# A change to a kernel

A Trainium2 kernel in raw Bass. Each change is traced through the code before it is run; then its result is given, and at the end why.

## The inputs

From the reference program:

~~~python
kernel_name = 'mk_adj_preln_d2_adj_r2_1d5219'
_drawn_inputs = setup_inputs
def setup_inputs(seed: int=0):
    np.random.seed(seed)
    _w = jnp.asarray
    def _rec_inputs():
        import jax
        import jax.numpy as jnp
        _gk = jax.random.key(seed)
        x = -0.0002928 + 1 * jax.random.normal(jax.random.fold_in(_gk, 1), (2048, 256), jnp.float32)
        _a = jax.random.bernoulli(jax.random.fold_in(_gk, 2), 0.0078125, (2048, 2048))
        _a = jnp.logical_or(_a, jnp.swapaxes(_a, -1, -2))
        _a = jnp.logical_or(_a, jnp.eye(2048, dtype=bool))
        _af = _a.astype(jnp.float32)
        _af = _af * jax.random.uniform(jax.random.fold_in(_gk, 3), (2048, 2048), jnp.float32, 0.05, 1000000000.0)
        adj = _af
        return (x, adj)
    x, adj = _rec_inputs()
    def _L0_gnn_setup():
        import jax, jax.numpy as jnp
        import numpy as np
        N_HEADS = 4
        N_HIDDEN = 256
        SLOPE = 0.01
        NEG = -1000000000.0
        key = jax.random.key(seed)
        k1, k2, k3, k4 = jax.random.split(key, 4)
        N, F_IN = (4096, 256)
        h = jax.random.normal(k1, (N, F_IN), dtype=jnp.float32)
        W = jax.random.normal(k2, (F_IN, N_HIDDEN * N_HEADS), dtype=jnp.float32) * 0.05
        a = jax.random.normal(k3, (N_HEADS, 2 * N_HIDDEN, 1), dtype=jnp.float32) * 0.05
        adj_mat = jnp.where(jax.random.uniform(k4, (N, N)) < 0.01, 0.0, NEG).astype(jnp.float32)
        return {'h': h, 'adj_mat': adj_mat, 'W': W, 'a': a}
    _L0_gnn_all = _L0_gnn_setup()
    _L0_gnn_in = {k: v for k, v in _L0_gnn_all.items() if k in ('W', 'a')}
    del _L0_gnn_all
    def _L1_gnn_setup():
        import jax, jax.numpy as jnp
        import numpy as np
        N = 4096
        F_IN = 256
        F_OUT = 256
        DENSITY = 0.01
        key = jax.random.key(seed)
        k_x, k_adj, k_w, k_b = jax.random.split(key, 4)
        input_features = jax.random.normal(k_x, (N, F_IN), dtype=jnp.float32)
        adj = (jax.random.uniform(k_adj, (N, N)) < DENSITY).astype(jnp.float32)
        idx = jnp.arange(N)
        adj = adj.at[idx, idx].set(1.0)
        W = jax.random.normal(k_w, (F_IN, F_OUT), dtype=jnp.float32) / np.sqrt(F_IN)
        b = jax.random.normal(k_b, (F_OUT,), dtype=jnp.float32) * 0.01
        return {'input_features': input_features, 'adj': adj, 'W': W, 'b': b}
    _L1_gnn_all = _L1_gnn_setup()
    _L1_gnn_in = {k: v for k, v in _L1_gnn_all.items() if k in ('W', 'b')}
    del _L1_gnn_all
    return {'x': x, 'adj': adj, 'L0_gnn_W': _L0_gnn_in['W'], 'L0_gnn_a': _L0_gnn_in['a'], 'L1_gnn_W': _L1_gnn_in['W'], 'L1_gnn_b': _L1_gnn_in['b']}
def setup_inputs(seed=0):
    import zlib
    import numpy as np
    out = dict(_drawn_inputs(seed))
    spreads = {}
    factors = {'L1_gnn_b': 6.897}
    for name, (base, spread) in spreads.items():
        noise = np.random.default_rng([zlib.crc32(name.encode()), seed]).standard_normal(out[name].shape)
        drawn = base * np.exp(spread * noise) if base else spread * noise
        out[name] = jnp.asarray(drawn.astype(out[name].dtype))
    for name, factor in factors.items():
        out[name] = (out[name] * factor).astype(out[name].dtype)
    return out
~~~

## The kernel

This version passes the check below. Parts that the changes do not touch are left out, as marked.

~~~python
from contextlib import ExitStack
import concourse.bass as bass
from concourse import mybir
P = 128
N = 2048
F = 256
HEADS = 4
NB = N // P
FK = F // P
UNITS = NB * HEADS
CH = NB // 2
BUFS = 4
BANK = 512
SLOPE = 0.01
EPS = 1e-5
P_SCALE = 2.0 ** 15
H_SCALE = 2.0 ** 11
W_SCALE = 2.0 ** 15
HT_SCALE = 2.0 ** -19
OUT_SCALE = 1.0 / (HEADS * P_SCALE * H_SCALE * W_SCALE * HT_SCALE)
def gnn_kernel(nc, x, adj, w0, a0, w1, b1, out):
# ... lines 22 to 24 left out
    bf16 = mybir.dt.bfloat16
    u16 = mybir.dt.uint16
# ... lines 27 to 36 stand in the diff
        return t.rearrange("(c p t) f -> p c t f", p=P, t=2)
    ctx = ExitStack()
    with ctx:
        where = {"": (nc.sbuf_base + 31) // 32 * 32}
        def size(shape, dt):
            n = 1
            for s in shape[1:]:
# ... lines 44 to 51 left out
        def alias(name, shape, dt, over, skip=0):
            return nc.alloc_sbuf_tensor_at(name, shape, dt, offset=where[over] + skip)
        D = place("dst_rows", [P, HEADS, N], fp32)
        AT = place("mask_t", [P, NB, CH, P, 2], u8)
        H = place("h_w_split", [P, HEADS, NB, 2 * F], fp16)
# ... lines 57 to 60 left out
        TA = place("probs_hi_t", [P, 2, NB, P], fp16)
        TB = place("probs_lo_t", [P, 2, NB, P], fp16)
# ... lines 63 to 66 left out
        DP = place("dst_pieces", [P, BANK], bf16)
        ident = place("ident", [P, P], fp32)
        src = place("src_bias", [P, UNITS], fp32)
        SEL = place("pick_rows", [P, HEADS], bf16)
# ... lines 71 to 77 left out
        out_scale = column(1)
# ... lines 79 to 81 left out
        late1, late2 = column(1), column(1)
        w_scale = column(1)
        MRL = alias("mask_rows_last", [P, N], u8, "adj_rows", 3 * N)
        def mask_slot(b):
            return AT[:, bass.ds(b, 1), :, :, :].rearrange("p b c i t -> p (b c i t)")
        HT1 = alias("h1_t", [P, FK, P], fp32, "x1_norm")
# ... lines 88 to 103 stand in the diff
        o += 4 * NB
        RS = alias("x_rstd", [P, NB], fp32, "x1_norm", o)
        o += 4 * NB
        MB = alias("x_bias", [P, NB], fp32, "x1_norm", o)
        o += 4 * NB
        WM = alias("w_max", [P, 8], fp32, "x1_norm", o)
        o += 4 * 8
        ST = alias("x_stats", [P, NB, 6], fp32, "x1")
        HIN = alias("hidden_in", [P, CH, 2, F], fp32, "adj_rows")
        HO = alias("hidden_split", [P, NB, 2 * F], f32r, "dst_rows")
        X1R = alias("x1_in", [P, CH, 2, F], fp32, "h_w_split")
        MC = alias("mask_columns", [P, BUFS, NB, P], f32r, "probs_hi")
        OH = alias("out_half", [P, BUFS, F], fp32, "h_w_split", 4 * NB * F)
        OX = alias("out_half_x1", [P, BUFS, F], fp32, "h_w_split", 4 * NB * F + 4 * BUFS * F)
        OUT = alias("out_rows", [P, 2, F], fp32, "h_w_split", 4 * NB * F + 8 * BUFS * F)
        deg = alias("deg", [P, NB], fp32, "h_w_split", 4 * NB * F + 10 * BUFS * F)
        rdeg = alias("rdeg", [P, NB], fp32, "h_w_split", 4 * NB * F + 10 * BUFS * F + 4 * NB)
# ... lines 121 to 132 stand in the diff
        x_in = [sem(f"x_in{g}") for g in range(4)]
        w0_in, a0_in, w1_in, b1_in = sem("w0_in"), sem("a0_in"), sem("w1_in"), sem("b1_in")
        adj_in, xres_in = [sem("adj_in0"), sem("adj_in1")], sem("xres_in")
# ... lines 136 to 157 stand in the diff
        probs_ready = sem("probs_ready")
        rsum_ready, rinv_ready = sem("rsum_ready"), sem("rinv_ready")
# ... lines 160 to 174 left out
        deg_ready, rdeg_ready, out_ready = sem("deg_ready"), sem("rdeg_ready"), sem("out_ready")
# ... lines 176 to 178 left out
        GROUPS = 2 * NB
# ... lines 180 to 183 left out
        def block_loop(eng, body, first=4, last=2):
            for ib in range(first):
                body(ib, ib % 2)
            with eng.Fori(first // 2, (NB - last) // 2) as pair:
                for parity in range(2):
                    body(2 * pair + parity, parity)
            for ib in range(NB - last, NB):
                body(ib, ib % 2)
        def final(ib):
            return isinstance(ib, int) and ib == NB - 1
        def logits_of(h, parity):
            return E[:, h, :] if h < HEADS - 1 else ADJ[:, parity, :]
# ... lines 196 to 206 stand in the diff
            def passed(b):
                if not isinstance(b, int):
# ... lines 209 to 224 left out
            def load_adj(ib, parity):
                if isinstance(ib, int) and ib == 1:
                    sp.wait_ge(pieces_ready, 1)
# ... lines 228 to 245 left out
            def transpose_mask(b):
# ... lines 247 to 251 left out
                last = isinstance(b, int) and b == NB - 1
                rows = MRL[:, :] if last else mask_slot(b + 1)
                sp.dma_start_transpose(mask_slot(b).bitcast(u16).rearrange("p (c i) -> p c i", c=CH),
                                       rows.bitcast(u16)).then_inc(mask_in, 16)
# ... lines 256 to 259 left out
            def slot(ib, h, parity):
# ... lines 261 to 271 left out
                if h == 1 and not (isinstance(ib, int) and ib + 2 >= NB):
# ... lines 273 to 277 left out
                    sp.wait_ge(mask_in, 16 * NB)
                    load_hidden(0)
# ... lines 280 to 298 stand in the diff
            transpose_hi(1, 1)
            transpose_lo(1, 1)
# ... lines 301 to 314 left out
            def store(c, t):
                sp.wait_ge(out_ready, 2 * c + t + 1)
                passed(c)
                rows = paired(out)[:, bass.ds(c, 1), t, :].rearrange("p b f -> p (b f)")
                sp.dma_start(rows, OUT[:, t, :]).then_inc(out_stored[t], 16)
# ... lines 320 to 325 left out
        def _(pool):
            nc.gpsimd.memset(ident[:, :], 0.0).then_inc(zeroed, 1)
            nc.gpsimd.memset(power[:, :], -0.5).then_inc(power_ready, 1)
# ... lines 329 to 335 stand in the diff
                pool.wait_ge(x_var_ready, g + 1)
                nc.gpsimd.tensor_scalar(VE[:, c], MV[:, c, 1], EPS, None, ALU.add).then_inc(x_veps_ready, 1)
                pool.wait_ge(x_veps_ready, g + 1)
                nc.gpsimd.tensor_tensor(RS[:, c], VE[:, c], power[:, :], ALU.pow).then_inc(x_rstd_ready, 1)
            def rstd_of(b):
                pool.wait_ge(mv_ready, b + 1)
                pool.sem_inc(passed_pool, 1)
                nc.gpsimd.tensor_scalar(veps[:, :], mv[:, 1:2], EPS, None, ALU.add).then_inc(veps_ready, 1)
# ... lines 344 to 349 left out
            def half_x1(c, t, j):
# ... lines 351 to 357 left out
                nc.gpsimd.tensor_tensor(OX[:, j, :], OH[:, j, :], res, ALU.add).then_inc(half_x1_ready, 1)
# ... lines 359 to 364 left out
            for j in range(BUFS):
                if j == 2:
                    pool.wait_ge(x1_in[1], 16)
# ... lines 368 to 436 stand in the diff
                act.wait_ge(logits_ready, u + 1)
                if past(u, HEADS):
                    act.wait_ge(rinv_ready, u - HEADS + 1)
                nc.scalar.activation(rows, rows, ACT.Exp, scale=-1.0,
                                     bias=nmax[:, h:h + 1], accum_out=rsum[:, h:h + 1]).then_inc(probs_ready, 1)
# ... lines 442 to 447 left out
            def h1_relu(b):
                act.wait_ge(h1_transposed, b + 1)
                nc.scalar.activation(HT1[:, :, :], PH.rearrange("p (k c) -> p k c", k=FK),
                                     ACT.Relu).then_inc(h1_ready, 1)
# ... lines 452 to 467 left out
            def cast(c, t, j):
# ... lines 469 to 479 left out
                for half in range(2):
                    rows = AT[:, bass.ds(2 * c + half, 1), :, t::2, :].rearrange("p b c m s -> p (b c) s m")
                    last = nc.scalar.activation(
                        MC[:, j, :, half * P // 2:(half + 1) * P // 2].rearrange("p (c s) m -> p c s m", s=2),
                        rows, ACT.Copy)
                last.then_inc(cast_ready, 1)
            def hidden_high(n):
                lo, hi = PARTS[n]
# ... lines 488 to 519 stand in the diff
                    slot(ib, h, parity)
            block_loop(act, body)
# ... lines 522 to 527 left out
            def out_half(q, j):
# ... lines 529 to 534 left out
                nc.scalar.activation(OH[:, j, :], AC[j][:, F:2 * F], ACT.Copy,
                                     scale=rdeg[:, bass.ds(q, 1)]).then_inc(out_half_ready, 1)
# ... lines 537 to 542 left out
                    cast(2 * quad + 2 + j // 2, j % 2, j)
            for j in range(BUFS):
# ... lines 545 to 558 stand in the diff
                    for k in range(FK):
                        c = (b * FK + k) * P
# ... lines 561 to 602 stand in the diff
            def seed(u, h):
                pe.wait_ge(relu_ready, u + 1)
                for c in range(4):
                    rows = slice(32 * c, 32 * c + 3 * HEADS)
                    last = nc.tensor.matmul(R[:, BANK * c:BANK * (c + 1)],
                                            SEL[rows, h:h + 1].to_broadcast([3 * HEADS, P]), DP[rows, :],
                                            start=False, stop=True, skip_group_check=True)
                last.then_inc(seeded, 1)
            def multiply(u, k, ib, h, parity):
# ... lines 612 to 615 left out
                for b in range(NB):
                    if b == NB // 2 and has(u + 4):
                        seed(u + 4, h)
                    last = nc.tensor.matmul(ACC[parity][:, :], TA[:, e, b, :], H[:, h, b, :],
                                            start=(h == 0 and b == 0), stop=False)
                last.then_inc(hi_multiplied, 1)
            def multiply_low(k, h, parity):
                e = h % 2
                pe.wait_ge(lo_in[e], 16 * (k + 1))
                for b in range(NB):
                    last = nc.tensor.matmul(ACC[parity][:, F:2 * F], TB[:, e, b, :], H[:, h, b, 0:F],
                                            start=False, stop=(h == HEADS - 1 and b == NB - 1))
                last.then_inc(unit_multiplied, 1)
            def transpose_h1(b):
# ... lines 630 to 632 left out
                for k in range(FK):
                    last = nc.tensor.transpose(PH[:, k * P:(k + 1) * P], HN1[:, k * P:(k + 1) * P], ident[:, :])
                last.then_inc(h1_transposed, 1)
            def hidden(b):
# ... lines 637 to 639 left out
                for k in range(FK):
                    last = nc.tensor.matmul(PG, HT1[:, k, :], W1[:, k, :],
                                            start=(k == 0), stop=(k == FK - 1))
                last.then_inc(hid_summed, 1)
            def slot(ib, h, parity):
# ... lines 645 to 648 left out
                    hidden(ib - 2)
# ... lines 650 to 666 stand in the diff
                for h in range(HEADS):
                    slot(ib, h, parity)
            block_loop(pe, body)
            def aggregate(q, j, lo=0, hi=NB):
# ... lines 671 to 674 left out
                for b in range(lo, hi):
                    last = nc.tensor.matmul(AC[j], MC[:, j, b, :], HO[:, b, :],
                                            start=(b == 0), stop=(b == NB - 1))
                if hi == NB:
                    last.then_inc(out_summed, 1)
# ... lines 680 to 698 left out
        def _(vec):
            chain = [0]
            def link(ins):
                chain[0] += 1
                ins.then_inc(vec_step, 1)
                vec.wait_ge(vec_step, chain[0])
            def x_bias(g):
                c = slice(4 * g, 4 * g + 4)
# ... lines 707 to 712 stand in the diff
                if last:
                    vec.wait_ge(probs_lo_ready, UNITS - 4)
                if not isinstance(ib, int):
# ... lines 716 to 780 stand in the diff
                if h == 0:
# ... lines 782 to 789 left out
                nc.vector.tensor_tensor_reduce(out=logits_of(h, parity), in0=R[:, :], in1=ADJ[:, parity, :],
                                               scale=-1.0, scalar=3.0e38, op0=ALU.add, op1=ALU.min,
                                               accum_out=nmax[:, h:h + 1]).then_inc(logits_ready, 1)
            def low(v, k, h, parity):
# ... lines 794 to 796 left out
                nc.vector.scalar_tensor_tensor(PB[:, h % 2, :], logits_of(h, parity), rinv[:, h:h + 1],
                                               PA[:, h % 2, :], ALU.mult, ALU.subtract).then_inc(probs_lo_ready, 1)
            def row_inverse(u, h):
                vec.wait_ge(probs_ready, u + 1)
                if past(u, HEADS):
                    vec.wait_ge(probs_lo_ready, u - HEADS + 1)
                nc.vector.tensor_scalar(rsum[:, h:h + 1], rsum[:, h:h + 1], 1.0 / P_SCALE, None,
                                        ALU.mult).then_inc(rsum_ready, 1)
                vec.wait_ge(rsum_ready, u + 1)
                if not isinstance(u, int):
                    vec.sem_inc(passed_vec, 1)
                nc.vector.reciprocal(rinv[:, h:h + 1], rsum[:, h:h + 1]).then_inc(rinv_ready, 1)
            def x1_sum(b, parity):
                vec.wait_ge(xres_in, 16 * (b + 1))
                vec.wait_ge(unit_multiplied, 4 * b + 4)
                nc.vector.scalar_tensor_tensor(X1[:, :], ACC[parity][:, F:2 * F], out_scale[:, :], X1[:, :],
                                               ALU.mult, ALU.add).then_inc(x1_half_ready, 1)
# ... lines 814 to 816 left out
                nc.vector.scalar_tensor_tensor(X1[:, :], ACC[parity][:, 0:F], out_scale[:, :], X1[:, :],
                                               ALU.mult, ALU.add).then_inc(x1_ready, 1)
# ... lines 819 to 831 left out
            def hidden(b):
                vec.wait_ge(hid_summed, b + 1)
                nc.vector.tensor_tensor(HID[:, :], PG, B1[:, :], ALU.add).then_inc(hid_ready, 1)
# ... lines 835 to 859 left out
            def degree(q):
                if isinstance(q, int) and q == 0:
                    vec.wait_ge(mask_in, 16 * NB)
                    vec.wait_ge(unit_multiplied, UNITS - 2)
                c, t = (q // 2, q % 2) if isinstance(q, int) else q
# ... lines 865 to 871 stand in the diff
                nc.vector.reciprocal(rdeg[:, bass.ds(at, 1)], deg[:, bass.ds(at, 1)]).then_inc(rdeg_ready, 1)
            def hidden_low(n):
                lo, hi = PARTS[n]
                vec.wait_ge(hid_hi_ready, n + 1)
# ... lines 876 to 905 stand in the diff
                    slot(ib, h, parity)
# ... lines 907 to 914 left out
            def finish(c, t, j):
# ... lines 916 to 922 left out
                nc.vector.scalar_tensor_tensor(OUT[:, t, :], AC[j][:, 0:F], rdeg[:, bass.ds(q, 1)], OX[:, j, :],
                                               ALU.mult, ALU.add).then_inc(out_ready, 1)
# ... lines 925 to 949 left out
~~~

## The check

Each version is built for the chip and then run in the instruction-level simulator with its race detector on. The run must end, and the outputs must be finite and agree with the reference within bounds. A version can fail by a data race, a semaphore race, a deadlock, NaN or inf, wrong values, a read of memory that it has not written, or a refusal by the build. The simulator fills memory that was never written with NaN and refuses most reads of bytes that still belong to an earlier tile.

## Change 1, to the kernel above

~~~diff
--- before.py
+++ after.py
@@ -27,10 +27,10 @@
     u8 = mybir.dt.uint8
     ALU = mybir.AluOpType
     ACT = mybir.ActivationFunctionType
-    AX = mybir.AxisListType
+    AX0 = mybir.AxisListType
     x1_dram = nc.dram_tensor("x1_scratch", (N, F), fp32, kind="Internal").ap()
     hid_dram = nc.dram_tensor("hidden_scratch", (N, F), fp32, kind="Internal").ap()
-    dst_dram = nc.dram_tensor("dst_scratch", (3, HEADS, N), fp32, kind="Internal").ap()
+    dst_dram = nc.dram_tensor("dst_scratch", (HEADS, N), fp32, kind="Internal").ap()
     def blocks(t):
         return t.rearrange("(b p) f -> p b f", p=P)
     def paired(t):
@@ -88,16 +88,18 @@
         HID = alias("hidden", [P, F], fp32, "x1_norm")
         XA = alias("x_all", [P, NB, F], fp32, "logits")
         WR = alias("w0_raw", [P, FK, HEADS * F], fp32, "dst_rows", 4 * 2 * N)
-        AB = alias("a_rows", [P, HEADS, 2 * F], fp32, "dst_rows", 4 * 3 * N)
+        WT = alias("w0_t", [P, HEADS, FK, FK, P], fp32, "dst_rows", 4 * 3 * N)
+        WAX = alias("wa_spread", [P, FK, 4, P], fp32, "dst_rows", 4 * N)
         HT = alias("h_t", [P, FK, N], fp32, "probs_hi")
-        JUNK = alias("junk", [P, FK * 2 * HEADS, F], fp32, "probs_hi_t")
-        SD = alias("src_dst_rows", [2 * HEADS, N], fp32, "probs_hi_t")
+        SD = alias("src_dst_rows", [P, BANK], fp32, "probs_hi_t")
         DS = alias("dst_split", [P, BANK], fp32, "adj_rows", 4 * N)
         WS = alias("w0_split", [P, 2, FK, HEADS * F], fp16, "mask_t", 4 * N)
         HS = alias("h_split", [P, 2, FK, N], fp16, "mask_t", 8 * N)
         o = 0
-        WA = alias("wa", [P, FK, 2, HEADS], fp32, "x1_norm", o)
-        o += 4 * FK * 2 * HEADS
+        AX = alias("a_columns", [P, 4, HEADS, FK], fp32, "x1_norm", o)
+        o += 4 * 4 * HEADS * FK
+        AR = alias("a_rows", [2 * HEADS * FK, P], fp32, "x1_norm", o)
+        o += 4 * P
         MV = alias("x_mean_var", [P, NB, 2], fp32, "x1_norm", o)
         o += 4 * NB * 2
         VE = alias("x_var_eps", [P, NB], fp32, "x1_norm", o)
@@ -121,12 +123,15 @@
         def psum(name, cols):
             return ctx.enter_context(nc.psum_tensor(name, [P, cols], fp32))
         R = psum("ps_relu", N)
-        ACC = [psum(f"ps_acc{i}", BANK) for i in range(2)]
-        PHB, PGB = psum("ps_h", BANK), psum("ps_g", BANK)
+        Q = psum("ps_q", N)
+        PW = [Q[:, BANK * j:BANK * (j + 1)] for j in range(4)]
+        ACC, PHB, PGB = PW[0:2], PW[2], PW[3]
         PH, PG = PHB[:, 0:F], PGB[:, 0:F]
-        PP = [R[:, 0:2 * BANK], R[:, 2 * BANK:4 * BANK]]
-        PS = [ACC[0], ACC[1], PHB, PGB]
-        PW = [ACC[1], PHB, PGB]
+        PP = [Q[:, 0:2 * BANK], Q[:, 2 * BANK:4 * BANK]]
+        AXP = PGB[:, 0:2 * HEADS * FK].rearrange("p (h s c) -> p h s c", h=HEADS, s=2)
+        MAXT, MAXB = R[0:1, 0:P], R[:, BANK:BANK + 2]
+        WAP = R[:, 2 * BANK:2 * BANK + FK * 4 * HEADS].rearrange("p (k q h) -> p k q h", k=FK, q=4)
+        DSP, SRT = R[:, 2 * BANK:3 * BANK], R[:, 3 * BANK:4 * BANK]
         AC = [R[:, BANK * j:BANK * (j + 1)] for j in range(BUFS)]
         def sem(name):
             return ctx.enter_context(nc.semaphore(name))
@@ -136,22 +141,23 @@
         x1_stored, hid_stored = sem("x1_stored"), sem("hid_stored")
         hid_in = [sem(f"hid_in{n}") for n in range(4)]
         x1_in, out_stored = [sem("x1_in0"), sem("x1_in1")], [sem("out_stored0"), sem("out_stored1")]
-        dst_stored, dst_in = sem("dst_stored"), [None] + [sem(f"dst_in{h}") for h in range(1, HEADS)]
-        pieces_in = sem("pieces_in")
+        dst_stored, dst_in = sem("dst_stored"), [sem(f"dst_in{h}") for h in range(HEADS)]
         zeroed, ident_ready, power_ready = sem("zeroed"), sem("ident_ready"), sem("power_ready")
         vec_step = sem("vec_step")
         x_veps_ready = sem("x_veps_ready")
         x_var_ready, x_rstd_ready, x_bias_ready = sem("x_var_ready"), sem("x_rstd_ready"), sem("x_bias_ready")
-        h_ready, h_hi_ready, h_lo_ready = sem("h_ready"), sem("h_hi_ready"), sem("h_lo_ready")
+        h_ready = [sem(f"h_ready{g}") for g in range(4)]
+        h_hi_ready, h_lo_ready = sem("h_hi_ready"), sem("h_lo_ready")
         h_transposed, ht_ready = sem("h_transposed"), sem("ht_ready")
-        wa_ready = sem("wa_ready")
+        a_turned, a_ready, w_turned, wt_ready = sem("a_turned"), sem("a_ready"), sem("w_turned"), sem("wt_ready")
+        wa_summed, wa_zeroed, wa_ready = sem("wa_summed"), sem("wa_zeroed"), sem("wa_ready")
         w_max_ready, w_max_turned, w_max_found, w_max_spread = (
             sem("w_max_ready"), sem("w_max_turned"), sem("w_max_found"), sem("w_max_spread"))
         w_scale_ready, w_hi_ready, w_lo_ready = sem("w_scale_ready"), sem("w_hi_ready"), sem("w_lo_ready")
         sd_summed, sd_ready = sem("sd_summed"), sem("sd_ready")
-        dst0_spread, dst0_ready = sem("dst0_spread"), sem("dst0_ready")
+        dst0_spread = sem("dst0_spread")
         src_transposed, src_ready = sem("src_transposed"), sem("src_ready")
-        split_zeroed, pieces_ready = sem("split_zeroed"), sem("pieces_ready")
+        pieces_ready = sem("pieces_ready")
         hw_summed, hw_hi_ready, hw_lo_ready = sem("hw_summed"), sem("hw_hi_ready"), sem("hw_lo_ready")
         relu_ready, seeded = sem("relu_ready"), sem("seeded")
         logits_ready = sem("logits_ready")
@@ -196,11 +202,13 @@
         block = ctx.enter_context(nc.Block())
         @block.sync
         def _(sp):
-            for g in range(4):
+            def load_x(g):
                 sp.dma_start(XA[:, 4 * g:4 * g + 4, :], blocks(x)[:, 4 * g:4 * g + 4, :]).then_inc(x_in[g], 16)
+            load_x(0)
+            load_x(1)
             sp.dma_start(WR[:, :, :], w0.rearrange("(k p) d -> p k d", p=P)).then_inc(w0_in, 16)
-            sp.dma_start(AB[:, :, :].rearrange("p h d -> p (h d)"),
-                         a0.rearrange("h d o -> (h d o)").partition_broadcast(P)).then_inc(a0_in, 16)
+            load_x(2)
+            load_x(3)
             sp.dma_start(ADJ[:, 0, :], adj[0:P, :]).then_inc(adj_in[0], 16)
             sp.dma_start(W1[:, :, :], w1.rearrange("(k p) f -> p k f", p=P)).then_inc(w1_in, 16)
             sp.dma_start(B1[:, :], b1.partition_broadcast(P)).then_inc(b1_in, 16)
@@ -280,19 +288,19 @@
                 if final(ib) and h == 2:
                     sp.wait_ge(probs_lo_ready, UNITS)
                     load_hidden(1)
+            sp.wait_ge(sd_ready, 1)
+            for c in range(4):
+                sp.dma_start(dst_dram[:, BANK * c:BANK * (c + 1)], SD[32 * c:32 * c + HEADS, :])\
+                    .then_inc(dst_stored, 16)
+            sp.wait_ge(dst_stored, 64)
+            def load_dst(h):
+                sp.dma_start(D[:, h, :], dst_dram[h, :].partition_broadcast(P)).then_inc(dst_in[h], 16)
+            load_dst(1)
+            sp.wait_ge(w_lo_ready, 2)
+            load_dst(2)
+            load_dst(3)
+            load_dst(0)
             transpose_mask(0)
-            sp.wait_ge(sd_ready, 4)
-            for q in range(3):
-                sp.dma_start(dst_dram[q, :, :], SD[HEADS:2 * HEADS, :]).then_inc(dst_stored, 16)
-            sp.wait_ge(dst_stored, 48)
-            sp.wait_ge(split_zeroed, 1)
-            for c in range(4):
-                sp.dma_start(DS[32 * c:32 * c + 3 * HEADS, :],
-                             dst_dram.rearrange("q h n -> (q h) n")[:, BANK * c:BANK * (c + 1)])\
-                    .then_inc(pieces_in, 16)
-            sp.wait_ge(w_lo_ready, 1)
-            for h in range(1, HEADS):
-                sp.dma_start(D[:, h, :], dst_dram[0, h, :].partition_broadcast(P)).then_inc(dst_in[h], 16)
             load_adj(1, 1)
             transpose_hi(0, 0)
             transpose_lo(0, 0)
@@ -329,7 +337,7 @@
             pool.wait_ge(zeroed, 1)
             nc.gpsimd.affine_select(out=ident[:, :], in_=ident[:, :], compare_op=ALU.not_equal, fill=1.0,
                                     base=0, pattern=[[-1, P]], channel_multiplier=1).then_inc(ident_ready, 1)
-            nc.gpsimd.memset(DS[:, :], 0.0).then_inc(split_zeroed, 1)
+            nc.gpsimd.memset(WAX[:, :, :, :], 0.0).then_inc(wa_zeroed, 1)
             pool.wait_ge(power_ready, 1)
             for g in range(4):
                 c = slice(4 * g, 4 * g + 4)
@@ -368,69 +376,77 @@
                 half_x1(CH - 2 + j // 2, j % 2, j)
         @block.scalar
         def _(act):
+            nc.scalar.dma_start(AR[:, :], a0.rearrange("h d o -> (h d o)").rearrange("(r d) -> r d", d=P))\
+                .then_inc(a0_in, 16)
+            def a_columns():
+                act.wait_ge(a_turned, 1)
+                for q in range(4):
+                    last = nc.scalar.activation(AX[:, q, :, :], AXP[:, :, 0 if q == 3 else 1, :], ACT.Copy)
+                last.then_inc(a_ready, 1)
             def h_relu(g):
-                act.wait_ge(x_bias_ready, g + 1)
+                act.wait_ge(x_bias_ready, 1)
                 for b in range(4 * g, 4 * g + 4):
                     last = nc.scalar.activation(XA[:, b, :], XA[:, b, :], ACT.Relu, scale=RS[:, b:b + 1],
                                                 bias=MB[:, b:b + 1])
-                last.then_inc(h_ready, 1)
+                last.then_inc(h_ready[g], 1)
+            def w_columns(half):
+                act.wait_ge(w_turned, half + 1)
+                nc.scalar.activation(WT[:, 2 * half:2 * half + 2, :, :, :].rearrange("p h k d c -> p (h k d c)"),
+                                     R[:, 2 * BANK * half:2 * BANK * (half + 1)], ACT.Copy).then_inc(wt_ready, 1)
             def h_columns(g):
                 act.wait_ge(h_transposed, g + 1)
                 nc.scalar.activation(
                     HT[:, :, 4 * g * P:(4 * g + 4) * P].rearrange("p k (b c) -> p b k c", b=4),
                     PP[g % 2].rearrange("p (b k c) -> p b k c", b=4, k=FK),
-                    ACT.Copy).then_inc(ht_ready, 1)
+                    ACT.Relu).then_inc(ht_ready, 1)
             def h_high(g):
                 c = slice(4 * g * P, (4 * g + 4) * P)
                 act.wait_ge(ht_ready, g + 1)
                 nc.scalar.activation(HS[:, 0, :, c], HT[:, :, c], ACT.Copy, scale=H_SCALE).then_inc(h_hi_ready, 1)
-            h_relu(0)
+            def w_high(pair):
+                c = slice(2 * F * pair, 2 * F * (pair + 1))
+                act.wait_ge(w_scale_ready, 1)
+                nc.scalar.activation(WS[:, 0, :, c], WR[:, :, c], ACT.Copy, scale=w_scale[:, :]).then_inc(w_hi_ready, 1)
+            a_columns()
             h_relu(1)
+            w_columns(0)
+            w_columns(1)
             h_columns(0)
-            h_relu(2)
             h_columns(1)
-            h_relu(3)
+            w_high(0)
+            h_high(0)
             h_columns(2)
             h_columns(3)
-            def dst0_rows(g):
-                act.wait_ge(dst0_spread, g + 1)
-                nc.scalar.activation(D[:, 0, BANK * g:BANK * (g + 1)], R[:, BANK * g:BANK * (g + 1)], ACT.Copy)\
-                    .then_inc(dst0_ready, 1)
-            def w_high():
-                act.wait_ge(w_scale_ready, 1)
-                nc.scalar.activation(WS[:, 0, :, :], WR[:, :, :], ACT.Copy, scale=w_scale[:, :]).then_inc(w_hi_ready, 1)
-            h_high(0)
-            w_high()
-            for g in range(4):
-                act.wait_ge(sd_summed, g + 1)
-                nc.scalar.activation(SD[:, BANK * g:BANK * (g + 1)], PS[g][0:2 * HEADS, :], ACT.Copy, scale=SLOPE)\
-                    .then_inc(sd_ready, 1)
-                if g >= 1:
-                    h_high(g)
-            for g in range(4):
-                dst0_rows(g)
+            h_high(1)
+            act.wait_ge(sd_summed, 1)
+            nc.scalar.activation(SD[:, :], DSP, ACT.Copy).then_inc(sd_ready, 1)
+            h_high(2)
             act.wait_ge(src_transposed, 1)
             nc.scalar.activation(
-                src[:, :].rearrange("p (b h) -> p b h", h=HEADS),
-                ACC[0][:, 0:NB * 2 * HEADS].rearrange("p (b s h) -> p b s h", s=2, h=HEADS)[:, :, 0, :],
+                src[:, :].rearrange("p (c q h) -> p c q h", c=4, h=HEADS),
+                SRT.rearrange("p (q c r) -> p c q r", q=4, c=4)[:, :, :, 3 * HEADS:4 * HEADS],
                 ACT.Copy, scale=(1.0 - SLOPE) / SLOPE).then_inc(src_ready, 1)
+            h_high(3)
+            w_high(1)
             def hw_high(g):
                 pair, b = g // NB, g % NB
                 act.wait_ge(hw_summed, g + 1)
                 nc.scalar.activation(H[:, 2 * pair:2 * pair + 2, b, 0:F],
-                                     PW[g % 3][:, :].rearrange("p (h f) -> p h f", h=2),
+                                     PW[g % 4][:, :].rearrange("p (h f) -> p h f", h=2),
                                      ACT.Copy, scale=HT_SCALE).then_inc(hw_hi_ready, 1)
             def relu_term(u, h):
+                rows = D[:, h, :]
                 if isinstance(u, int) and u == 0:
                     act.wait_ge(src_ready, 1)
-                    act.wait_ge(dst0_ready, 4)
+                    act.wait_ge(dst0_spread, 1)
+                    rows = R[:, :]
                 else:
                     act.wait_ge(logits_ready, u)
-                if isinstance(u, int) and 1 <= u < HEADS:
-                    act.wait_ge(dst_in[u], 16)
+                if isinstance(u, int) and 1 <= u <= HEADS:
+                    act.wait_ge(dst_in[h], 16)
                 if not isinstance(u, int):
                     act.sem_inc(passed_act, 1)
-                nc.scalar.activation(R[:, :], D[:, h, :], ACT.Relu, scale=(1.0 - SLOPE) / SLOPE,
+                nc.scalar.activation(R[:, :], rows, ACT.Relu, scale=(1.0 - SLOPE) / SLOPE,
                                      bias=src[:, bass.ds(u, 1)]).then_inc(relu_ready, 1)
             def exp(u, h, parity):
                 rows = logits_of(h, parity)
@@ -488,32 +504,34 @@
                 act.wait_ge(hid_in[n], 16)
                 nc.scalar.activation(HO[:, 2 * lo:2 * hi, 0:F], HIN[:, lo:hi, :, :].rearrange("p c t f -> p (c t) f"),
                                      ACT.Copy).then_inc(hid_hi_ready, 1)
-            for g in range(4):
+            for g in range(3):
                 hw_high(g)
             relu_term(0, 0)
-            for g in range(4, 10):
+            for g in range(3, 8):
                 hw_high(g)
             relu_term(1, 1)
-            hw_high(10)
+            hw_high(8)
             exp(0, 0, 0)
-            for g in range(11, 14):
+            for g in range(9, 13):
                 hw_high(g)
             relu_term(2, 2)
+            hw_high(13)
+            exp(1, 1, 0)
             hw_high(14)
-            exp(1, 1, 0)
             high(0, 0, 0, 0)
             for g in range(15, 18):
                 hw_high(g)
             relu_term(3, 3)
             hw_high(18)
             exp(2, 2, 0)
+            hw_high(19)
             high(1, 0, 1, 0)
-            for g in range(19, 22):
+            for g in range(20, 23):
                 hw_high(g)
             relu_term(4, 0)
-            hw_high(22)
+            hw_high(23)
             exp(3, 3, 0)
-            for g in range(23, GROUPS):
+            for g in range(24, GROUPS):
                 hw_high(g)
             def body(ib, parity):
                 for h in range(HEADS):
@@ -545,14 +563,11 @@
                 out_half(NB - BUFS + j, j)
         @block.tensor
         def _(pe):
-            def keep_warm(n, moving, stationary):
+            def keep_warm(n):
                 for _ in range(n):
-                    nc.tensor.matmul(ACC[0][:, 0:moving.shape[-1]], stationary, moving, start=True, stop=True)
-            pe.wait_ge(ident_ready, 1)
-            pe.wait_ge(x_in[1], 16)
-            keep_warm(16, ident[:, :], ident[:, :])
-            for g in range(4):
-                pe.wait_ge(h_ready, g + 1)
+                    nc.tensor.matmul(SRT[:, 0:P], ident[:, :], ident[:, :], start=True, stop=True)
+            def turn_h(g):
+                pe.wait_ge(h_ready[g], 1)
                 if g >= 2:
                     pe.wait_ge(ht_ready, g - 1)
                 for b in range(4):
@@ -561,42 +576,80 @@
                         last = nc.tensor.transpose(PP[g % 2][:, c:c + P], XA[:, 4 * g + b, k * P:(k + 1) * P],
                                                    ident[:, :])
                 last.then_inc(h_transposed, 1)
-                if g < 3:
-                    keep_warm(6, ident[:, :], ident[:, :])
-            def spread_dst0(g):
-                pe.wait_ge(sd_ready, g + 1)
-                pick0 = ident[0:2 * HEADS, HEADS:HEADS + 1].to_broadcast([2 * HEADS, P])
-                nc.tensor.matmul(R[:, BANK * g:BANK * (g + 1)], pick0, SD[:, BANK * g:BANK * (g + 1)],
-                                 start=True, stop=True).then_inc(dst0_spread, 1)
+            def scores(c):
+                pe.wait_ge(ht_ready, c + 1)
+                for k in range(FK):
+                    last = nc.tensor.matmul(DSP, WAX[:, k, c, :], HT[:, k, BANK * c:BANK * (c + 1)],
+                                            start=(c == 0 and k == 0), stop=(c == 3 and k == FK - 1))
+                if c == 3:
+                    last.then_inc(sd_summed, 1)
+            pe.wait_ge(ident_ready, 1)
+            keep_warm(12)
+            pe.wait_ge(a0_in, 16)
+            nc.tensor.transpose(PGB[:, 0:2 * HEADS * FK], AR[:, :], ident[0:2 * HEADS * FK, 0:2 * HEADS * FK]).then_inc(a_turned, 1)
+            turn_h(0)
+            pe.wait_ge(w0_in, 16)
+            for half in range(2):
+                for h in range(2 * half, 2 * half + 2):
+                    for k in range(FK):
+                        for d in range(FK):
+                            c = h * BANK + (k * FK + d) * P
+                            f = h * F + d * P
+                            last = nc.tensor.transpose(R[:, c:c + P], WR[:, k, f:f + P], ident[:, :])
+                last.then_inc(w_turned, 1)
+            pe.wait_ge(a_ready, 1)
+            turn_h(1)
+            pe.wait_ge(wt_ready, 1)
             pe.wait_ge(w_max_ready, 1)
-            nc.tensor.transpose(PGB[0:1, 0:P], WM[:, 0:1], ident[:, :]).then_inc(w_max_turned, 1)
+            nc.tensor.transpose(MAXT, WM[:, 0:1], ident[:, :]).then_inc(w_max_turned, 1)
+            pe.wait_ge(wt_ready, 2)
+            for h in range(HEADS):
+                for k in range(FK):
+                    for d in range(FK):
+                        last = nc.tensor.matmul(WAP[:, k, :, h], WT[:, h, k, d, :], AX[:, :, h, d],
+                                                start=(d == 0), stop=(d == FK - 1))
+            last.then_inc(wa_summed, 1)
             pe.wait_ge(w_max_found, 1)
-            nc.tensor.matmul(PHB[:, 0:2], ident[0:1, 0:1].to_broadcast([1, P]), WM[0:1, 2:4],
+            nc.tensor.matmul(MAXB, ident[0:1, 0:1].to_broadcast([1, P]), WM[0:1, 2:4],
                              start=True, stop=True).then_inc(w_max_spread, 1)
+            keep_warm(6)
+            turn_h(2)
             pe.wait_ge(wa_ready, 1)
-            pe.wait_ge(w_scale_ready, 1)
-            for g in range(4):
-                pe.wait_ge(ht_ready, g + 1)
-                for k in range(FK):
-                    last = nc.tensor.matmul(PS[g][0:2 * HEADS, :], WA[:, k, :, :], HT[:, k, BANK * g:BANK * (g + 1)],
-                                            start=(k == 0), stop=(k == FK - 1))
-                last.then_inc(sd_summed, 1)
-                if g >= 1:
-                    spread_dst0(g - 1)
-            spread_dst0(3)
-            for b in range(NB):
-                last = nc.tensor.transpose(ACC[0][:, b * 2 * HEADS:(b + 1) * 2 * HEADS], SD[:, b * P:(b + 1) * P],
-                                           ident[0:2 * HEADS, 0:2 * HEADS])
-            last.then_inc(src_transposed, 1)
+            scores(0)
+            scores(1)
+            turn_h(3)
+            scores(2)
+            scores(3)
+            def src_columns():
+                pe.wait_ge(sd_ready, 1)
+                for q in range(4):
+                    last = nc.tensor.transpose(SRT[:, P * q:P * (q + 1)], SD[:, P * q:P * (q + 1)], ident[:, :])
+                last.then_inc(src_transposed, 1)
+            def spread_dst0():
+                pe.wait_ge(pieces_ready, 1)
+                pe.wait_ge(src_ready, 1)
+                for c in range(4):
+                    rows = slice(32 * c, 32 * c + 3 * HEADS)
+                    last = nc.tensor.matmul(R[:, BANK * c:BANK * (c + 1)],
+                                            SEL[rows, 0:1].to_broadcast([3 * HEADS, P]), DP[rows, :],
+                                            start=True, stop=True)
+                last.then_inc(dst0_spread, 1)
             def weigh(g):
                 pair, b = g // NB, g % NB
                 c = slice(2 * F * pair, 2 * F * (pair + 1))
-                if g >= 3:
-                    pe.wait_ge(hw_lo_ready, g - 2)
+                if g == 0:
+                    pe.wait_ge(ht_ready, 4)
+                if pair == 0 and b % 4 == 0:
+                    pe.wait_ge(h_hi_ready, b // 4 + 1)
+                    pe.wait_ge(h_lo_ready, b // 4 + 1)
+                if b == 0:
+                    pe.wait_ge(w_lo_ready, pair + 1)
+                if g >= 4:
+                    pe.wait_ge(hw_lo_ready, g - 3)
                 i = 0
                 for left, right in ((0, 0), (0, 1), (1, 0)):
                     for k in range(FK):
-                        last = nc.tensor.matmul(PW[g % 3][:, :], HS[:, left, k, b * P:(b + 1) * P], WS[:, right, k, c],
+                        last = nc.tensor.matmul(PW[g % 4][:, :], HS[:, left, k, b * P:(b + 1) * P], WS[:, right, k, c],
                                                 start=(i == 0), stop=(i == 5))
                         i += 1
                 last.then_inc(hw_summed, 1)
@@ -650,17 +703,14 @@
                 multiply_low(k, h, parity)
                 if h == 3 and past(ib, 1):
                     transpose_h1(ib - 1)
-            pe.wait_ge(w_lo_ready, 1)
-            pe.wait_ge(h_hi_ready, 4)
-            pe.wait_ge(h_lo_ready, 4)
-            pe.wait_ge(sd_ready, 4)
-            pe.wait_ge(src_ready, 1)
             for g in range(GROUPS):
                 weigh(g)
-                if g == 7:
-                    pe.wait_ge(pieces_ready, 1)
-                if 7 <= g <= 19 and g % 4 == 3:
-                    seed((g - 7) // 4, (g - 7) // 4 % 4)
+                if g == 0:
+                    src_columns()
+                if g == 2:
+                    spread_dst0()
+                if g % 5 == 0 and 1 <= g // 5 <= 4:
+                    seed(g // 5 - 1, g // 5 - 1)
             pe.wait_ge(hw_lo_ready, GROUPS)
             pe.wait_ge(w1_in, 16)
             def body(ib, parity):
@@ -707,6 +757,21 @@
                 vec.wait_ge(x_rstd_ready, g + 1)
                 nc.vector.scalar_tensor_tensor(MB[:, c], MV[:, c, 0], -1.0, RS[:, c], ALU.mult, ALU.mult)\
                     .then_inc(x_bias_ready, 1)
+            def x_stats(g):
+                vec.wait_ge(x_in[g], 16)
+                for b in range(4 * g, 4 * g + 4):
+                    last = nc.vector.bn_stats(ST[:, b, :], XA[:, b, :])
+                link(last)
+                for b in range(4 * g, 4 * g + 4):
+                    last = nc.vector.bn_aggr(MV[:, b, :], ST[:, b, :])
+                last.then_inc(x_var_ready, 1)
+            def x_norm(g):
+                vec.wait_ge(x_rstd_ready, g + 1)
+                vec.wait_ge(x_var_ready, g + 1)
+                for b in range(4 * g, 4 * g + 4):
+                    last = nc.vector.tensor_scalar(XA[:, b, :], XA[:, b, :], MV[:, b, 0:1], RS[:, b:b + 1],
+                                                   ALU.subtract, ALU.mult)
+                last.then_inc(h_ready[g], 1)
             def mask_rows(ib, parity):
                 vec.wait_ge(adj_in[parity], 8 * (ib - parity) + 16)
                 last = isinstance(ib, int) and ib == NB - 1
@@ -716,65 +781,65 @@
                     vec.sem_inc(passed_vec, 1)
                 rows = MRL[:, :] if last else mask_slot(ib + 1)
                 nc.vector.tensor_scalar(rows, ADJ[:, parity, :], 0.0, None, ALU.not_equal).then_inc(mask_rows_ready, 1)
-            for g in range(4):
-                vec.wait_ge(x_in[g], 16)
-                for b in range(4 * g, 4 * g + 4):
-                    last = nc.vector.bn_stats(ST[:, b, :], XA[:, b, :])
-                link(last)
-                for b in range(4 * g, 4 * g + 4):
-                    last = nc.vector.bn_aggr(MV[:, b, :], ST[:, b, :])
-                last.then_inc(x_var_ready, 1)
-                if g >= 1:
-                    x_bias(g - 1)
-            x_bias(3)
-            vec.wait_ge(w0_in, 16)
-            nc.vector.tensor_reduce(WM[:, 0:1], WR[:, :, :], AX.XY, ALU.max, apply_absolute_value=True)\
-                .then_inc(w_max_ready, 1)
-            vec.wait_ge(a0_in, 16)
-            for k in range(FK):
-                for s in range(2):
-                    for h in range(HEADS):
-                        last = nc.vector.tensor_tensor_reduce(
-                            out=JUNK[:, (k * 2 + s) * HEADS + h, :], in0=WR[:, k, h * F:(h + 1) * F],
-                            in1=AB[:, h, s * F:(s + 1) * F], scale=1.0,
-                            scalar=0.0, op0=ALU.mult, op1=ALU.add, accum_out=WA[:, k, s, h:h + 1])
-                if k == 0:
-                    vec.wait_ge(w_max_turned, 1)
-                    link(nc.vector.tensor_reduce(WM[0:1, 4:5], PGB[0:1, 0:P], AX.X, ALU.max))
-                    link(nc.vector.tensor_scalar(WM[0:1, 2:3], WM[0:1, 4:5], 1e-30, None, ALU.max))
-                    nc.vector.reciprocal(WM[0:1, 3:4], WM[0:1, 2:3]).then_inc(w_max_found, 1)
-            last.then_inc(wa_ready, 1)
-            vec.wait_ge(w_max_spread, 1)
-            nc.vector.tensor_scalar(out_scale[:, :], PHB[:, 0:1], OUT_SCALE, None, ALU.mult)
-            nc.vector.tensor_scalar(w_scale[:, :], PHB[:, 1:2], W_SCALE, None, ALU.mult).then_inc(w_scale_ready, 1)
-            mask_rows(0, 0)
             vec.wait_ge(ident_ready, 1)
             quarter = ident[:, :].rearrange("p (c r) -> p c r", c=4)
             sel = ident[:, :].rearrange("p (c h) -> p h c", h=HEADS)
-            link(nc.vector.tensor_reduce(WM[:, 4:8], sel, AX.X, ALU.add))
+            link(nc.vector.tensor_reduce(WM[:, 4:8], sel, AX0.X, ALU.add))
             nc.vector.tensor_scalar(SEL[:, :], WM[:, 4:8], 1.0, None, ALU.mult)
-            nc.vector.tensor_reduce(late1[:, :], quarter[:, :, HEADS:3 * HEADS], AX.XY, ALU.add, negate=True)
-            link(nc.vector.tensor_reduce(late2[:, :], quarter[:, :, 2 * HEADS:3 * HEADS], AX.XY, ALU.add, negate=True))
-            vec.wait_ge(w_hi_ready, 1)
-            nc.vector.scalar_tensor_tensor(WS[:, 1, :, :], WR[:, :, :], w_scale[:, :], WS[:, 0, :, :],
-                                           ALU.mult, ALU.subtract).then_inc(w_lo_ready, 1)
-            for g in range(4):
+            nc.vector.tensor_reduce(late1[:, :], quarter[:, :, HEADS:3 * HEADS], AX0.XY, ALU.add, negate=True)
+            link(nc.vector.tensor_reduce(late2[:, :], quarter[:, :, 2 * HEADS:3 * HEADS], AX0.XY, ALU.add, negate=True))
+            def w_low(pair):
+                c = slice(2 * F * pair, 2 * F * (pair + 1))
+                vec.wait_ge(w_hi_ready, pair + 1)
+                nc.vector.scalar_tensor_tensor(WS[:, 1, :, c], WR[:, :, c], w_scale[:, :], WS[:, 0, :, c],
+                                               ALU.mult, ALU.subtract).then_inc(w_lo_ready, 1)
+            def h_low(g):
                 c = slice(4 * g * P, (4 * g + 4) * P)
                 vec.wait_ge(h_hi_ready, g + 1)
                 nc.vector.scalar_tensor_tensor(HS[:, 1, :, c], HT[:, :, c], H_SCALE, HS[:, 0, :, c],
                                                ALU.mult, ALU.subtract).then_inc(h_lo_ready, 1)
+            def pieces():
+                vec.wait_ge(sd_summed, 1)
+                rest = DSP
+                for late in (late1, late2):
+                    link(nc.vector.tensor_scalar(DP[:, :], rest, 1.0, None, ALU.mult))
+                    link(nc.vector.scalar_tensor_tensor(DS[:, :], DP[:, :], late[:, :], rest, ALU.mult, ALU.add))
+                    rest = DS[:, :]
+                nc.vector.tensor_scalar(DP[:, :], rest, 1.0, None, ALU.mult).then_inc(pieces_ready, 1)
+            x_stats(0)
+            x_stats(1)
+            x_norm(0)
+            x_bias(1)
+            vec.wait_ge(w0_in, 16)
+            nc.vector.tensor_reduce(WM[:, 0:1], WR[:, :, :], AX0.XY, ALU.max, apply_absolute_value=True)\
+                .then_inc(w_max_ready, 1)
+            x_stats(2)
+            vec.wait_ge(w_max_turned, 1)
+            link(nc.vector.tensor_reduce(WM[0:1, 4:5], MAXT, AX0.X, ALU.max))
+            link(nc.vector.tensor_scalar(WM[0:1, 2:3], WM[0:1, 4:5], 1e-30, None, ALU.max))
+            nc.vector.reciprocal(WM[0:1, 3:4], WM[0:1, 2:3]).then_inc(w_max_found, 1)
+            x_stats(3)
+            x_norm(2)
+            vec.wait_ge(w_max_spread, 1)
+            nc.vector.tensor_scalar(out_scale[:, :], MAXB[:, 0:1], OUT_SCALE, None, ALU.mult)
+            nc.vector.tensor_scalar(w_scale[:, :], MAXB[:, 1:2], W_SCALE, None, ALU.mult).then_inc(w_scale_ready, 1)
+            vec.wait_ge(wa_zeroed, 1)
+            vec.wait_ge(wa_summed, 1)
+            for c in range(4):
+                last = nc.vector.tensor_scalar(WAX[:, :, c, 32 * c:32 * c + 4 * HEADS],
+                                               WAP.rearrange("p k q h -> p k (q h)"), SLOPE, None, ALU.mult)
+            last.then_inc(wa_ready, 1)
+            x_norm(3)
+            w_low(0)
+            h_low(0)
+            h_low(1)
+            pieces()
             vec.wait_ge(b1_in, 16)
-            def pieces():
-                vec.wait_ge(pieces_in, 64)
-                for late in (late1, late2):
-                    link(nc.vector.tensor_scalar(DP[:, :], DS[:, :], 1.0, None, ALU.mult))
-                    link(nc.vector.scalar_tensor_tensor(DS[:, :], DP[:, :], late[:, :], DS[:, :], ALU.mult, ALU.add))
-                nc.vector.tensor_scalar(DP[:, :], DS[:, :], 1.0, None, ALU.mult).then_inc(pieces_ready, 1)
             def hw_low(g):
                 pair, b = g // NB, g % NB
                 vec.wait_ge(hw_hi_ready, g + 1)
                 nc.vector.scalar_tensor_tensor(H[:, 2 * pair:2 * pair + 2, b, F:2 * F],
-                                               PW[g % 3][:, :].rearrange("p (h f) -> p h f", h=2), HT_SCALE,
+                                               PW[g % 4][:, :].rearrange("p (h f) -> p h f", h=2), HT_SCALE,
                                                H[:, 2 * pair:2 * pair + 2, b, 0:F],
                                                ALU.mult, ALU.subtract).then_inc(hw_lo_ready, 1)
             def logits(u, ib, h, parity):
@@ -865,7 +930,7 @@
                 at = 2 * c + t
                 nc.vector.tensor_reduce(deg[:, bass.ds(at, 1)],
                                         AT[:, :, bass.ds(c, 1), :, t].rearrange("p b c i -> p (b c) i"),
-                                        AX.XY, ALU.add).then_inc(deg_ready, 1)
+                                        AX0.XY, ALU.add).then_inc(deg_ready, 1)
                 vec.wait_ge(deg_ready, at + 1)
                 if not isinstance(at, int):
                     vec.sem_inc(passed_vec, 1)
@@ -876,30 +941,36 @@
                 nc.vector.tensor_tensor(HO[:, 2 * lo:2 * hi, F:2 * F],
                                         HIN[:, lo:hi, :, :].rearrange("p c t f -> p (c t) f"),
                                         HO[:, 2 * lo:2 * hi, 0:F], ALU.subtract).then_inc(hid_lo_ready, 1)
-            for g in range(4):
-                hw_low(g)
-            pieces()
-            for g in range(4, 8):
-                hw_low(g)
+            hw_low(0)
+            h_low(2)
+            hw_low(1)
+            h_low(3)
+            hw_low(2)
+            w_low(1)
+            hw_low(3)
+            mask_rows(0, 0)
+            hw_low(4)
             logits(0, 0, 0, 0)
-            for g in range(8, 12):
+            for g in range(5, 10):
                 hw_low(g)
             logits(1, 0, 1, 0)
-            hw_low(12)
+            hw_low(10)
             row_inverse(0, 0)
-            for g in range(13, 16):
+            for g in range(11, 15):
                 hw_low(g)
             logits(2, 0, 2, 0)
+            hw_low(15)
+            row_inverse(1, 1)
             hw_low(16)
             low(0, 0, 0, 0)
-            row_inverse(1, 1)
             for g in range(17, 20):
                 hw_low(g)
             logits(3, 0, 3, 0)
             hw_low(20)
+            row_inverse(2, 2)
+            hw_low(21)
             low(1, 0, 1, 0)
-            row_inverse(2, 2)
-            for g in range(21, GROUPS):
+            for g in range(22, GROUPS):
                 hw_low(g)
             def body(ib, parity):
                 for h in range(HEADS):
~~~

### Trace

1. Hunks in order.
 - `AX` becomes `AX0`; `dst_dram` shrinks to (HEADS, N).
 - Aliases: `AB`, `JUNK` and `WA` go. `WT`, `WAX`, `AX` and `AR` arrive; `SD` becomes [128, 512].
 - PSUM: `R` (4 banks) plus `Q` (4 banks). `PW` is the four Q banks, `PP` moves to Q, and `MAXT`, `MAXB`, `WAP`, `DSP`, `SRT` sit in R.
 - Semaphores: `h_ready` is split into four; new ones cover the a and W turns.
 - SP: x and W loads are reordered, `dst_stored` is awaited at 64, there are four `load_dst`, and `transpose_mask(0)` moves later.
 - Pool zeroes `WAX` instead of `DS`.
 - ACT: `AR` DMA, `a_columns`, `w_columns`, split `w_high`, new order, `relu_term(0)` in place on R.
 - PE: new prologue, `spread_dst0` from `DP`, `weigh` over four banks, seeds at g=5, 10, 15, 20.
 - DVE: `x_norm`, split `w_low`, `pieces` from PSUM, new order.

2. Space. PSUM is 2048+2048 fp32 columns, eight banks, all of it. `x1_norm`: AX 128, AR 512, MV 128, VE 64, RS 64, MB 64, WM 32 give 992 bytes, under the 1024 of `HID` on the same base. In `dst_rows`: WAX 8192..12288, WR 16384..24576, WT 24576..32768, within D's 32768. They are disjoint.

3. D over those aliases. `load_dst(1)` covers 8192..16384 and lands on WAX, whose last reader is `scores(3)`. SP passed `sd_ready` 1, which follows `sd_summed`. `load_dst(2)` lands on WR, and `sp.wait_ge(w_lo_ready, 2)` follows both halves of `w_high` and `w_low`; PE's transposes and the max reduction are earlier in that chain. `load_dst(3)` lands on WT, read before `wa_summed`. Row 0 has no early tenant. All closed.

4. Layout of a and W. `AR` row is h*4+s*2+c, and `AXP` unpacks (h s c). `AX[:, q, h, d]` holds dst for q=0..2 and src for q=3. R column h*512+(k*2+d)*128 matches `WT` (h k d c), so `WAP[:, k, q, h]` is the sum over both d blocks. Each (k,h) pair opens with start and closes before the next group; a later start clears only bits, not data. Finished sums survive.

5. Do scores mix chunks? `WAX[:, k, c, :]` is nonzero only at 32c..32c+15, and pool's memset fills the rest, with `wa_zeroed` awaited. DSP row 32c+q*4+h gets chunk c; the other chunks add zeros. Every one of 128 rows is written, so `SD`, `DS` and `DP` hold no unwritten bytes. Start is only at c=0,k=0, and `turn_h(3)` between chunks writes Q banks, leaving DSP's bits alone.

6. Pieces. `late1` is -1 on rows 4..11 of each 32, `late2` on 8..11, so rows 0..3, 4..7 and 8..11 give high, middle and low parts of the slope-scaled dst. The second pass reads `DS` after a `link`. One PSUM input per instruction is legal. DS shares bytes with ADJ parity 1, and `load_adj` for ib 1 waits `pieces_ready`.

7. Src. `SRT` column q*128+32c+r on partition n is token 512c+128q+n, so block 4c+q. The output view (c q h) agrees, and rows 12..15 are src. The dst DMA takes rows 32c..32c+3 into columns 512c.., four DMAs, total 64 awaited. Correct.

8. PSUM reuse. PE writes the upper half of R while ACT reads the lower: different banks. `MAXT` (bank 0) waits `wt_ready` 1; `WAP` (bank 2) and `MAXB` (bank 1) wait 2. `scores` waits `wa_ready`, after DVE read WAP. `AXP` is in Q bank 3; `turn_h(1)` follows `pe.wait_ge(a_ready, 1)`. `turn_h(2)` and `(3)` wait `ht_ready` 1 and 2. `weigh(0)` waits `ht_ready` 4. `weigh(4)` waits `hw_lo_ready` 1.

9. Can ACT and DVE read DSP together? ACT copies it to SD after `sd_summed`; DVE's `pieces` waits the same semaphore. Nothing orders them. The Trainium skill warns that on silicon even two reads of one bank by these engines collide. Both are reads, so there is no data conflict in the memory-race sense; whether the detector flags read against read is not settled by the code. This stays open as the leading risk. Writers are fenced: `spread_dst0` waits both `pieces_ready` and `src_ready`.

10. First unit in place. `spread_dst0` starts each R bank and sets its bits; ACT's Relu reads and overwrites R; seed(0) with start=False adds onto it. The skill says ACT writes leave the bits, so the bits are set and the add happens. Bank 3 was read by ACT before `src_ready`. `relu_term(4, 0)` waits `dst_in[0]`, covered by `1 <= u <= HEADS`.

11. Normalisation. Group 1 uses ACT with MB after `x_bias(1)`, the only bias, so the wait of 1 fits. Groups 0, 2, 3 use `x_norm` then Relu in `h_columns`; Relu twice on group 1 is harmless. `x_norm` waits both rstd and variance.

12. Prologue cycle check. `a_columns` needs only `AR` and ident. PE reaches the max transpose after `turn_h(1)`, fed by ACT; DVE then supplies `w_max_found`. `turn_h(2)` needs `x_norm(2)`, issued before DVE's `w_max_spread` wait. `turn_h(3)` needs `x_norm(3)`, after `wa_ready`, which needs only earlier PE work and Pool's `wa_zeroed`. ACT's `h_high(1)` precedes its `sd_summed` wait, so `h_low(1)` does not block `pieces`.

13. Steady start. weigh 0, src transposes, weigh 1, 2, spread, weigh 3, 4 (hw_lo 1), 5 (hw_lo 2), seed(0). ACT does hw_high 0..2, relu 0, 3..7, then `relu_term(1)`, needing logits 0, issued after `hw_low(4)`. Logits 1 needs seed(1) after weigh(10), which needs hw_lo 7; DVE has issued hw_low up to 9 first. `hw_low(9)` needs hw_high(9), after exp(0), whose logits are done.

14. Middle and end. Logits 2 follows hw_low(14); ACT reaches hw_high(14) after exp(1). `high(0)` needs row_inverse(0), issued after hw_low(10). Seed(2) follows weigh(15), needing hw_lo 12. Logits 3 needs seed(3) after weigh(20), hw_lo 17, and DVE has issued through 19. `relu_term(4)` follows hw_high(22), needing weigh 22 and hw_lo 19. hw_high(23) needs hw_lo 20. weigh(16) needs `w_lo_ready` 2, issued after hw_low(2). No cycle.

15. Other overlays. XA lies under logits; its last reader `turn_h(3)` precedes logits(0). HT lies under `probs_hi`; `high(0)` follows row_inverse(0), which follows h_low(3). SD lies under TA; `transpose_hi(0,0)` is behind SP's wait of 64 and, through probs, `src_ready`. mask_rows(0,0) writes slot 1, bytes 2048..4095, below WS at 8192. Any left-out use of the old `AX` enum cannot be seen.

16. Weighing. Index maps, overlays, bits and waits hold. The riskiest new access is the unordered pair of DSP reads; its overwrite is closed by `pe.wait_ge(pieces_ready, 1)` and `pe.wait_ge(src_ready, 1)`. The version is expected to pass; a bank conflict at DSP would be the first alternative.

Verdict before the run: it passes the check (chance of passing: 80 in 100).

### Result

The version failed with a data race.

~~~text
PsumBankConflict: PSUM bank conflict (core 0): Activation READ(ps_relu) and the earlier DVE READ(ps_relu) both use PSUM bank 2, partitions 0-31, and nothing orders them: the earlier instruction is DVE instruction #63 and engine Activation is only synchronized with DVE instructions through #59.
Prior Instruction I-3417 : DVE TensorScalarPtr wait:S[sd_summed]>=1 out=[dt.bfloat16@dst_pieces_62_set:[[512, 128], [1, 512]]] in=[dt.float32@ps_relu_set+1024:[[2048, 128], [1, 512]], 1] op0=AluOpType.mult reverse0=False op1=AluOpType.bypass reverse1=False apply_transpose=False is_tensor_scalar_addr=False is_scalar_tensor_tensor=False is_tensor_tensor_scan=False negate_second_output=False  update:S[vec_step]++1
Current Instruction I-785 : ACT Activation wait:S[sd_summed]>=1 out=[dt.float32@src_dst_rows_75_set:[[512, 128], [1, 512]]] in=[dt.float32@ps_relu_set+1024:[[2048, 128], [1, 512]], 0, 1, 0] func=ActivationFunctionType.Copy  update:S[sd_ready]++1
~~~

## Trying a fix

Step 9 found it: DVE #63 and the Activation copy to `SD` both read `DSP`, bank 2, after only `sd_summed`; Activation knows DVE through #59. `pieces` must instead await `sd_ready`, which ends ACT's read and needs nothing from `pieces`.

~~~diff
--- before.py
+++ after.py
@@ -800,5 +800,5 @@
                                                ALU.mult, ALU.subtract).then_inc(h_lo_ready, 1)
             def pieces():
-                vec.wait_ge(sd_summed, 1)
+                vec.wait_ge(sd_ready, 1)
                 rest = DSP
                 for late in (late1, late2):
~~~

`sd_ready` is raised once, by the copy of `DSP`, after its own wait on `sd_summed`, so both DVE reads follow ACT's and the matmuls. The copy needs `h_high(1)` and `scores(3)`, all fed by work ahead of `pieces`, so no cycle appears. Later shared reads of the Q banks follow `hw_hi_ready`. The remaining risk is a fault the early stop hid in the long prologue. Chance of passing: 83 in 100.

The patched version passed the check.

The run confirms that waiting on `sd_ready` removes the reported conflict and that no later fault stops this check; the patched version was not run on a chip. The patch cures the fault: ACT's copy ends before DVE reads `DSP`, still straight from PSUM. It gives up only the overlap of that copy with the start of `pieces()`, which was the fault itself. No other printed line needs the same mend.

## Why change 1 failed

The message and the PSUM skill page give the deciding rule: two different engines on one bank and quadrant must be ordered, reads against reads included. Before the change no such pair existed here: `pieces()` read `DS` in SBUF, filled by DMA and awaited with `vec.wait_ge(pieces_in, 64)`, while ACT alone copied the score banks.

On a chip (not run), the skill page reports that overlapping ACT and DVE reads raise `PSUM_COLLISION`, status 1004, and mostly return wrong data. Released by the same increment, the two reads would likely overlap, so harm is to be expected.

The trace in hindsight. Step 9 found the exact pair and wrote "Nothing orders them", then left the verdict open because "Both are reads, so there is no data conflict in the memory-race sense". It took as unsettled whether the check counts two reads. Step 16 then wrote that "bits and waits hold" and expected a pass; the waits did not hold for this pair. Step 9 itself recalled that such reads collide on silicon, so the two waits on `sd_summed` were enough to show a hazard; the message shows that the check counts it too.

Step 16 then offered `pe.wait_ge(pieces_ready, 1)` and `pe.wait_ge(src_ready, 1)` as the closing lines. They order PE's later overwrite after the readers; they do not order the readers with each other. The patched version adds that missing order.

To carry over. When a change lets two engines use one PSUM bank and quadrant, look for a chain of waits that orders the two accesses, even when both are reads; a semaphore from PE that releases both does not order them with each other.
